# A change to a kernel

A Trainium2 kernel in raw Bass. Each change is traced through the code before it is run; then its result is given, and at the end why.

## The inputs

From the reference program:

~~~python
kernel_name = 'mk_adj_preln_d1_adj_r2_a1190a'
_drawn_inputs = setup_inputs
def setup_inputs(seed: int=0):
    np.random.seed(seed)
    _w = jnp.asarray
    def _rec_inputs():
        import jax
        import jax.numpy as jnp
        _gk = jax.random.key(seed)
        x = -0.0005207 + 1.001 * jax.random.normal(jax.random.fold_in(_gk, 1), (4096, 128), jnp.float32)
        _a = jax.random.bernoulli(jax.random.fold_in(_gk, 2), 0.00195312, (4096, 4096))
        _a = jnp.logical_or(_a, jnp.eye(4096, dtype=bool))
        _af = _a.astype(jnp.float32)
        _af = _af * jax.random.uniform(jax.random.fold_in(_gk, 3), (4096, 4096), jnp.float32, 0.05, 1)
        adj = _af
        return (x, adj)
    x, adj = _rec_inputs()
    def _L0_gnn_setup():
        import jax, jax.numpy as jnp
        import numpy as np
        D_IN = 128
        D_ATTN = 64
        STEPS = 2
        TOP_P = 0.9
        TAU = 1.0
        LN_EPS = 1e-05
        N_NODES = 4096
        def _top_p_attention(X, W1, W2, W3):
            q = X @ W1.T @ W2.T
            k = X @ W3.T
            logits = q @ k.T / TAU
            probs = jax.nn.softmax(logits, axis=-1)
            idx = jnp.argsort(-probs, axis=-1)
            sp = jnp.take_along_axis(probs, idx, axis=-1)
            cs = jnp.cumsum(sp, axis=-1)
            keep_sorted = cs - sp < TOP_P
            rows = jnp.arange(probs.shape[0])[:, None]
            mask = jnp.zeros(probs.shape, dtype=bool).at[rows, idx].set(keep_sorted)
            A = probs * mask
            return A / jnp.maximum(A.sum(-1, keepdims=True), 1e-12)
        key = jax.random.key(seed)
        ks = jax.random.split(key, 8)
        N, d, da, steps = (N_NODES, D_IN, D_ATTN, STEPS)
        X = jax.random.normal(ks[0], (N, d), dtype=jnp.float32)
        S = jax.random.uniform(ks[1], (N, N), dtype=jnp.float32)
        W1 = jax.random.normal(ks[2], (da, d), dtype=jnp.float32) / np.sqrt(d)
        W2 = jax.random.normal(ks[3], (da, da), dtype=jnp.float32) / np.sqrt(da)
        W3 = jax.random.normal(ks[4], (da, d), dtype=jnp.float32) / np.sqrt(d)
        U1 = jax.random.normal(ks[5], (steps, d, d), dtype=jnp.float32) / np.sqrt(d)
        U2 = jax.random.normal(ks[6], (steps, d, d), dtype=jnp.float32) / np.sqrt(d)
        ln_g = jnp.ones((d,), dtype=jnp.float32)
        ln_b = jnp.zeros((d,), dtype=jnp.float32)
        return {'X': X, 'S': S, 'W1': W1, 'W2': W2, 'W3': W3, 'U1': U1, 'U2': U2, 'ln_g': ln_g, 'ln_b': ln_b}
    _L0_gnn_all = _L0_gnn_setup()
    _L0_gnn_in = {k: v for k, v in _L0_gnn_all.items() if k in ('W1', 'W2', 'W3', 'U1', 'U2', 'ln_g', 'ln_b')}
    del _L0_gnn_all
    return {'x': x, 'adj': adj, 'L0_gnn_W1': _L0_gnn_in['W1'], 'L0_gnn_W2': _L0_gnn_in['W2'], 'L0_gnn_W3': _L0_gnn_in['W3'], 'L0_gnn_U1': _L0_gnn_in['U1'], 'L0_gnn_U2': _L0_gnn_in['U2'], 'L0_gnn_ln_g': _L0_gnn_in['ln_g'], 'L0_gnn_ln_b': _L0_gnn_in['ln_b']}
def setup_inputs(seed=0):
    import zlib
    import numpy as np
    out = dict(_drawn_inputs(seed))
    spreads = {'L0_gnn_ln_g': (1.0, 0.2), 'L0_gnn_ln_b': (0.0, 0.1)}
    factors = {}
    for name, (base, spread) in spreads.items():
        noise = np.random.default_rng([zlib.crc32(name.encode()), seed]).standard_normal(out[name].shape)
        drawn = base * np.exp(spread * noise) if base else spread * noise
        out[name] = jnp.asarray(drawn.astype(out[name].dtype))
    for name, factor in factors.items():
        out[name] = (out[name] * factor).astype(out[name].dtype)
    return out
~~~

## The kernel

This version passes the check below. Parts that the changes do not touch are left out, as marked.

~~~python
import math
from contextlib import ExitStack
import concourse.bass as bass
from concourse import mybir
F32 = mybir.dt.float32
BF16 = mybir.dt.bfloat16
I32 = mybir.dt.int32
U8 = mybir.dt.uint8
ALU = mybir.AluOpType
ACT = mybir.ActivationFunctionType
AX = mybir.AxisListType
P = 128
STEPS = 2
TOP_P = 0.9
LN_EPS = 1e-5
BANK = 512
BISECTIONS = 42
ROUND = 4e-6
EVALS = (1, 2)
GUESS = ((-14.8658, -0.6017, -0.04, -0.0704, 1.6025),
         (-12.0063, -0.1983, 0.487, -0.7893, 1.3023))
SAMPLE = 1024
AHEAD = (18.0, 17.0)
AHEAD_AGAIN = 14.0
SHRINK = 5.0
FEW = 30.0
PIECES = 16
ROUNDS = 6
def program(nc, x, adj_t, w1, w2_t, w3_t, u1_t, u2_t, ln_g, ln_b, eye, out):
    N, D = x.shape
    DA = w1.shape[0]
    NT = N // P
    LN2 = math.log(2.0)
    LOG_NODES = math.log(N / math.sqrt(2 * math.pi))
    PAIRS = NT // 2
    CHUNK = 2 * BANK
    NC = N // CHUNK
    NB = N // BANK
    JC = 4
    AB = 4
    AC = NT // JC
    FILLS = NB + (PAIRS - 1) * (2 * NB + 2) + NB + 2
    xa_dram = nc.dram_tensor("xa_next", [N, D], F32, kind="Internal").ap()
    xf_dram = nc.dram_tensor("xf_next", [N, D], F32, kind="Internal").ap()
    z_dram = nc.dram_tensor("z_sum", [N, D], F32, kind="Internal").ap()
    def tiled(ap):
        return ap.rearrange("(t p) d -> p t d", p=P)
    with ExitStack() as ctx:
        def sb(name, shape, dt=F32):
            return ctx.enter_context(nc.sbuf_tensor(name, shape, dt))
        def sem(name):
            return ctx.enter_context(nc.semaphore(name))
        ps_logits = ctx.enter_context(nc.psum_tensor("ps_logits", [P, 2, CHUNK], F32))
        ps_turn = ctx.enter_context(nc.psum_tensor("ps_turn", [P, 2, BANK], F32))
        ps_att = ctx.enter_context(nc.psum_tensor("ps_att", [P, BANK], F32))
        ps_adj = ctx.enter_context(nc.psum_tensor("ps_adj", [P, BANK], F32))
        xa = sb("xa", [P, NT, D])
        xf = sb("xf", [P, NT, D])
# ... lines 59 to 91 left out
        MOST = NT - 2
        z_most = logits[:, 0:MOST * D].rearrange("p (t d) -> p t d", d=D)
        squares = probs[:, 0, :].rearrange("p (t d) -> p t d", d=D)
        gain = q_ab[:, 0:2 * D].bitcast(F32)
# ... lines 96 to 114 left out
        def build_tile(tile, tiles=2):
            return probs_t[:, tile:tile + tiles, :].rearrange("p a b -> p (a b)")
# ... lines 117 to 146 left out
        eval_ready = sem("eval_ready")
        turn_full = sem("turn_full")
        turn_free = sem("turn_free")
        att_done = sem("att_done")
        att_copied = sem("att_copied")
        adj_done = sem("adj_done")
        adj_copied = sem("adj_copied")
        adj_loaded = [sem(f"adj_loaded{c}") for c in range(AB)]
        adj_used = sem("adj_used")
        adj_summed = sem("adj_summed")
        rows_done = sem("rows_done")
        rows_copied = sem("rows_copied")
        row_inv_ready = sem("row_inv_ready")
        x_pair_ready = sem("x_pair_ready")
        fin_ready = sem("fin_ready")
        z_ready = sem("z_ready")
        z_base_loaded = sem("z_base_loaded")
        stored = sem("stored")
        step_loaded = sem("step_loaded")
        step_done = sem("step_done")
        dve_seq = sem("dve_seq")
        pool_seq = sem("pool_seq")
        final_loaded = sem("final_loaded")
        final_stat = sem("final_stat")
        shifted = sem("shifted")
        final_ready = sem("final_ready")
        out_stored = sem("out_stored")
        norm_parts = ((z_most, MOST, slice(0, MOST)), (z_pair[:], NT - MOST, slice(MOST, NT)))
        block = ctx.enter_context(nc.Block())
        def fill_base(step, p):
            return FILLS * step + NB + (p - 1) * (2 * NB + 2)
        def pairs(eng, body):
            body(0)
            with eng.Fori(1, PAIRS - 1) as p:
                body(p)
            body(PAIRS - 1)
        def is_first(p):
            return isinstance(p, int) and p == 0
        def is_last(p):
            return isinstance(p, int) and p == PAIRS - 1
        def guesses(step, t):
            return (EVALS[0] + 1) * t if step == 0 else (EVALS[0] + 1) * NT + (EVALS[1] + 1) * t
        def moves(step, t):
            return EVALS[0] * t if step == 0 else EVALS[0] * NT + EVALS[1] * t
        def evals(step, t):
            return 2 * moves(step, t)
        STORES = 3
        def stored_before(step, p):
            return 16 * (STORES * p if step == 0 else STORES * PAIRS + p)
        @block.sync
        def _(sp):
            sp.dma_start(xa[:], tiled(x)).then_inc(loaded_x, 16)
            sp.dma_start(eye_sb[:], eye).then_inc(loaded_w, 16)
            sp.dma_start(w1_sb, w1).then_inc(loaded_w, 16)
# ... lines 201 to 207 left out
            def load_adj(step, p, chunks=range(AC)):
                sp.to_reg(p * (2 * P) * 4)
                n = AC * (PAIRS * step + p)
                for c in chunks:
                    src = adj_t[c * JC * P:(c + 1) * JC * P, bass.ts(p, 2 * P)].rearrange("(j q) i -> q j i", q=P)
                    if not (step == 0 and is_first(p) and c < AB):
                        sp.wait_ge(adj_used, n - AB + c + 1)
                        if step == 0:
                            sp.wait_ge(adj_summed, n - AB + c + 1)
                        elif is_first(p):
                            sp.wait_ge(adj_summed, AC * PAIRS)
                    sp.dma_start(adj_buf[:, c % AB], src).then_inc(adj_loaded[c % AB], 16)
            def rows(ap, p):
                return tiled(ap)[:, bass.ts(p, 2), :]
            def store(step, p):
                sp.to_reg(p * 2 * P * D * 4)
                sp.wait_ge(z_ready, PAIRS * step + p + 1)
                sp.dma_start(rows(z_dram, p), z_pair[:]).then_inc(stored, 16)
                if step == 0:
                    sp.dma_start(rows(xa_dram, p), fin[:, 0, :, D:2 * D]).then_inc(stored, 16)
                    sp.dma_start(rows(xf_dram, p), fin[:, 1, :, D:2 * D]).then_inc(stored, 16)
            def load_base(p):
                sp.to_reg(p * 2 * P * D * 4)
                if not is_first(p):
                    sp.wait_ge(z_ready, PAIRS + p)
                sp.dma_start(z_base, rows(z_dram, p)).then_inc(z_base_loaded, 16)
            for step in range(STEPS):
                def body(p):
                    if step == 1 and not is_first(p):
                        load_base(p - 1)
                    load_adj(step, p, range(AB, AC))
                    if not is_first(p):
                        store(step, p - 1)
                    if not is_last(p):
                        load_adj(step, p + 1, range(AB))
                if step == 0:
                    load_adj(0, 0, range(AB))
                pairs(sp, body)
                if step == 0:
                    load_adj(1, 0, range(AB))
                    store(0, PAIRS - 1)
                    sp.wait_ge(stored, stored_before(1, 0))
                    sp.wait_ge(step_done, 2)
                    sp.dma_start(xa[:], tiled(xa_dram)).then_inc(step_loaded, 16)
                    sp.dma_start(xf[:], tiled(xf_dram)).then_inc(step_loaded, 16)
            load_base(PAIRS - 1)
            sp.wait_ge(adj_done, STEPS * PAIRS)
            sp.dma_start(xf[:], tiled(x)).then_inc(final_loaded, 16)
            sp.wait_ge(logits_ready, STEPS * NT * NC)
            sp.dma_start(gain, ln_g.unsqueeze(0).to_broadcast([P, D])).then_inc(final_loaded, 16)
            sp.dma_start(shift, ln_b.unsqueeze(0).to_broadcast([P, D])).then_inc(final_loaded, 16)
            sp.wait_ge(exp_ready, 2 * STEPS * NT)
            sp.wait_ge(stats_ready, 2 * STEPS * NT)
            sp.wait_ge(stored, stored_before(1, PAIRS - 1))
            sp.dma_start(z_most, tiled(z_dram)[:, 0:MOST, :]).then_inc(final_loaded, 16)
            for half, tiles in enumerate((slice(0, MOST), slice(MOST, NT))):
                sp.wait_ge(final_ready, half + 1)
                sp.dma_start(tiled(out)[:, tiles, :], xf[:, tiles, :]).then_inc(out_stored, 16)
            sp.wait_ge(out_stored, 32)
        @block.tensor
        def _(pe):
            pe.wait_ge(loaded_w, 16 * 11)
            for half in range(2):
                mm = pe.matmul(ps_att[:, half * DA:(half + 1) * DA], w1_sb, w2t_sb, start=True, stop=True)
            mm.then_inc(wq_ready, 1)
            def build_qk(step):
                for g in range(NB):
                    n = NB * step + g
                    if step == 0 and g == 0:
                        pe.wait_ge(normed, 1)
                        pe.wait_ge(w_ready, 1)
                    if step == 1 and g == 0:
                        pe.wait_ge(step_loaded, 32)
                        pe.wait_ge(turn_free, FILLS)
                    turn_x(step, g)
                    if g > 0:
                        product(n - 1)
                product(NB * step + NB - 1)
            def turn_x(step, g):
                n = NB * step + g
                if n >= 2:
                    pe.wait_ge(xt_copied, n - 1)
                for j in range(BANK // P):
                    mm = pe.transpose(ps_turn[:, g % 2, j * P:(j + 1) * P], xa[:, 4 * g + j, :], eye_sb[:])
                mm.then_inc(xt_ready, 1)
            def product(n):
                pe.wait_ge(xt_copied, n + 1)
                if n >= 2:
                    pe.wait_ge(part1_sub, 2 * (n - 1))
                for w, weight in enumerate((wq2, wk2)):
                    mm = pe.matmul(ps_logits[:, n % 2, w * BANK:(w + 1) * BANK], weight[:].rearrange("p a b -> p (a b)"),
                                   x_t[n % 2], start=True, stop=True)
                mm.then_inc(qk_ready, 1)
            def logits_of(step, t, chunks=range(NC)):
                for c in chunks:
                    n = NC * NT * step + NC * t + c
                    if not (isinstance(n, int) and n < 2):
                        pe.wait_ge(logits_taken, n - 1)
                    for b in range(2):
                        dst = ps_logits[:, c % 2, b * BANK:(b + 1) * BANK]
                        cols = slice((2 * c + b) * BANK, (2 * c + b + 1) * BANK)
                        for m, (q, k) in enumerate(((q_ab, k_ab), (q_ab, k_ba), (q_ac, k_ca))):
                            mm = pe.matmul(dst, q[:, bass.ts(t, P)], k[:, cols], start=(m == 0), stop=(m == 2))
                    mm.then_inc(logits_ready, 1)
            def turn(step, t, par, base):
                pe.wait_ge(masked, NT * step + t + 1)
                for f in range(NB):
                    if not (isinstance(base, int) and base + f < 2):
                        pe.wait_ge(turn_free, base + f - 1)
                    for j in range(BANK // P):
                        blk = BANK // P * f + j
                        mm = pe.transpose(ps_turn[:, f % 2, j * P:(j + 1) * P], probs[:, par, blk * P:(blk + 1) * P],
                                          eye_sb[:])
                    mm.then_inc(turn_full, 1)
            def row_sums(p):
                pe.wait_ge(adj_summed, (p + 1) * AC)
                if not is_first(p):
                    pe.wait_ge(att_copied, p)
                for tile in range(2):
                    for m in range(4):
                        mm = pe.matmul(ps_att[:, 2 * P + tile:2 * P + tile + 1], row_acc[:, m, tile * P:(tile + 1) * P],
                                       ones[:], start=(m == 0), stop=(m == 3))
                mm.then_inc(rows_done, 1)
            def att_product(step, p, turned, tiles):
                if 0 in tiles:
                    pe.wait_ge(turn_free, turned)
                    if not (isinstance(p, int) and step == 0 and p == 0):
                        pe.wait_ge(att_copied, PAIRS * step + p)
                for j in tiles:
                    mm = pe.matmul(ps_att[:, 0:2 * P], xa[:, j, :], probs_t[:, j, :], start=(j == 0), stop=(j == NT - 1))
                if NT - 1 in tiles:
                    mm.then_inc(att_done, 1)
            def adj_product(step, p, chunks):
                n = PAIRS * step + p
                for c in chunks:
                    if c == 0 and not (isinstance(n, int) and n == 0):
                        pe.wait_ge(adj_copied, n)
                    pe.wait_ge(adj_loaded[c % AB], (n * (AC // AB) + c // AB + 1) * 16)
                    for j in range(JC):
                        mm = pe.matmul(ps_adj[:, 0:2 * P], xf[:, JC * c + j, :], adj_buf[:, c % AB, j, :],
                                       start=(c == 0 and j == 0), stop=False, skip_group_check=True)
                    mm.then_inc(adj_used, 1)
                if c < AC - 1:
                    return
                pe.wait_ge(x_pair_ready, n + 1)
                for tile in range(2):
                    mm = pe.matmul(ps_adj[:, tile * P:(tile + 1) * P], x_pair[:, tile, :], eye_sb[:], start=False,
                                   stop=(tile == 1), skip_group_check=True)
                mm.then_inc(adj_done, 1)
            def finish(step, p, base):
                n = PAIRS * step + p
                width = 2 * D if step == 0 else D
                for b, (src, ready) in enumerate(((att_t, att_copied), (adj_out_t, adj_copied))):
                    pe.wait_ge(ready, n + 1)
                    pe.wait_ge(turn_free, base + b - 1)
                    for tile in range(2):
                        mm = pe.matmul(ps_turn[:, b, tile * 2 * D:tile * 2 * D + width], src[:, tile * P:(tile + 1) * P],
                                       (u_eye if step == 0 else u_last)[:, b, :], start=True, stop=True)
                    mm.then_inc(turn_full, 1)
            for step in range(STEPS):
                build_qk(step)
                pe.wait_ge(qk_split, NB * (step + 1))
                pe.wait_ge(k_ca_placed, NB * (step + 1))
                pe.wait_ge(k_ba_placed, NB * (step + 1))
                logits_of(step, 0)
                logits_of(step, 1)
                def body(p):
                    if not is_last(p):
                        logits_of(step, 2 * p + 2, range(0, 2))
                    if not is_first(p):
                        base = fill_base(step, p)
                        turn(step, 2 * p - 1, 1, base)
                        if step == 0:
                            row_sums(p - 1)
                        att_product(step, p - 1, base + NB, range(0, 3 * NT // 4))
                    if not is_last(p):
                        logits_of(step, 2 * p + 2, range(2, NC))
                    if not is_first(p):
                        att_product(step, p - 1, base + NB, range(3 * NT // 4, NT))
                    if not is_last(p):
                        logits_of(step, 2 * p + 3, range(0, 2))
                    turn(step, 2 * p, 0, FILLS * step if is_first(p) else base + NB)
                    adj_product(step, p, range(0, AC // 2))
                    if not is_first(p):
                        finish(step, p - 1, base + 2 * NB)
                    adj_product(step, p, range(AC // 2, 3 * AC // 4))
                    if not is_last(p):
                        logits_of(step, 2 * p + 3, range(2, NC))
                    adj_product(step, p, range(3 * AC // 4, AC))
                pairs(pe, body)
                base = fill_base(step, PAIRS)
                turn(step, NT - 1, 1, base)
                if step == 0:
                    row_sums(PAIRS - 1)
                att_product(step, PAIRS - 1, base + NB, range(NT))
                finish(step, PAIRS - 1, base + NB)
                pe.drain().then_inc(step_done, 1)
        @block.scalar
        def _(act):
            act.wait_ge(squared, 1)
            act.activation(logits[:], xa[:].rearrange("p t d -> p (t d)"), ACT.Square).then_inc(squared, 1)
            act.wait_ge(squared, 3)
            act.activation(stat[:, 3, :], stat[:, 2, :], ACT.Sqrt).then_inc(squared, 1)
            act.wait_ge(wq_ready, 1)
            act.activation(wq2[:].rearrange("p a b -> p (a b)"), ps_att[:, 0:2 * DA], ACT.Copy).then_inc(w_ready, 1)
            def build_qk(step):
                first, end = NB * step, NB * (step + 1)
                lo, hi = slice(0, DA), slice(DA, 2 * DA)
                take_x(first)
                for n in range(first, end):
                    if n + 1 < end:
                        take_x(n + 1)
                    i = n % 2
                    act.wait_ge(qk_ready, n + 1)
                    if n >= 2:
# ... lines 423 to 435 left out
            def take_x(n):
                act.wait_ge(xt_ready, n + 1)
                if n >= 2:
                    act.wait_ge(qk_ready, n - 1)
                act.activation(x_t[n % 2], ps_turn[:, n % 2, :], ACT.Copy).then_inc(xt_copied, 1)
            def sample(step, t, par):
                n = NT * step + t
                sampled = unused[:, 0:SAMPLE]
                act.wait_ge(max_ready, n + 1)
                if not (isinstance(n, int) and n == 0):
                    act.wait_ge(eval_ready, evals(step, t))
                act.activation(sampled, logits[:, 0:SAMPLE], ACT.Copy, accum_out=raw[:, par, 0:1])\
                    .then_inc(stats_ready, 1)
                act.wait_ge(stats_ready, 2 * n + 1)
                act.activation(sampled, logits[:, 0:SAMPLE], ACT.Square, bias=neg_max[:, par:par + 1],
                               accum_out=raw[:, par, 1:2]).then_inc(stats_ready, 1)
            def exp_of(par, half):
                cols = slice(half * (N // 2), (half + 1) * (N // 2))
                act.activation(probs[:, par, cols], logits[:, cols], ACT.Exp, bias=neg_max[:, par:par + 1],
                               accum_out=half_mass[:, par, half:half + 1]).then_inc(exp_ready, 1)
            def measure(step, t, par, between=None):
                for m in range(EVALS[step]):
# ... lines 458 to 461 left out
                    if m == 0:
                        act.wait_ge(exp_ready, 2 * (NT * step + t + 1))
                        act.wait_ge(stats_ready, 2 * (NT * step + t + 1))
                    else:
                        act.wait_ge(eval_ready, 2 * n)
                    act.activation(unused[:], probs[:, par, :], ACT.Relu, scale=-1.0, bias=point[:, par, 0:1],
                                   accum_out=raw[:, par, 2:3]).then_inc(eval_ready, 1)
                    act.wait_ge(density_ready, n + 1)
                    act.activation(point[:, par, 1:4], expo[:, par, 1:4], ACT.Exp).then_inc(nodes_ready, 1)
                    act.wait_ge(eval_ready, 2 * n + 1)
                    act.activation(unused[:], probs[:, par, :], ACT.Sign, scale=-1.0, bias=point[:, par, 0:1],
                                   accum_out=raw[:, par, 3:4]).then_inc(eval_ready, 1)
                    if m == 0 and between:
                        between()
            def take_turned(base, par, fills=range(NB)):
                for f in fills:
                    act.wait_ge(turn_full, base + f + 1)
                    act.activation(probs_t[:, 4 * f:4 * f + 4, par * P:(par + 1) * P],
                                   ps_turn[:, f % 2, :].rearrange("p (j i) -> p j i", i=P),
                                   ACT.Copy).then_inc(turn_free, 1)
            def copy_adj(step, p):
                n = PAIRS * step + p
                act.wait_ge(adj_done, n + 1)
                if not (isinstance(n, int) and n == 0):
                    act.wait_ge(turn_full, fill_of_finish(step, p - 1))
                act.activation(adj_out_t[:], ps_adj[:, 0:2 * P], ACT.Copy).then_inc(adj_copied, 1)
            def fill_of_finish(step, p):
                if isinstance(p, int) and p < 0:
                    return FILLS * step
                return fill_base(step, p + 1) + 2 * NB + 2
            def copy_att(step, p):
                n = PAIRS * step + p
                act.wait_ge(att_done, n + 1)
                if step == 0:
                    if not (isinstance(p, int) and p == 0):
                        act.wait_ge(row_inv_ready, p)
                    act.activation(row_sum[:], ps_att[:, 2 * P:2 * P + 2], ACT.Copy).then_inc(rows_copied, 1)
                act.activation(att_t[:], ps_att[:, 0:2 * P], ACT.Copy).then_inc(att_copied, 1)
            def take_finished(step, p, base, b):
                width = 2 * D if step == 0 else D
                act.wait_ge(turn_full, base + b + 1)
                if b == 0:
                    act.wait_ge(masked, NT * step + 2 * p + 2)
                    if not (step == 0 and isinstance(p, int) and p == 0):
                        act.wait_ge(stored, stored_before(step, p))
                        act.wait_ge(z_ready, PAIRS * step + p)
                elif step == 0:
                    act.wait_ge(row_inv_ready, p + 1)
                inv = kept_inv if b == 0 else row_inv
                for tile in range(2):
                    last = act.activation(fin[:, b, tile, 0:width], ps_turn[:, b, tile * 2 * D:tile * 2 * D + width],
                                          ACT.Copy, scale=inv[:, bass.ds(2 * p + tile, 1)])
                    last.then_inc(fin_ready, 1)
                act.drain().then_inc(turn_free, 1)
            def square(half):
                act.wait_ge(final_stat, 4 * half + 1)
                z, _, tiles = norm_parts[half]
                act.activation(squares[:, tiles, :], z, ACT.Square).then_inc(final_stat, 1)
            def root(half):
                act.wait_ge(final_stat, 4 * half + 3)
                tiles = norm_parts[half][2]
                act.activation(stat[:, 3, tiles], stat[:, 2, tiles], ACT.Sqrt).then_inc(final_stat, 1)
            for step in range(STEPS):
# ... lines 525 to 527 left out
                act.wait_ge(k_ba_placed, NB * (step + 1))
                before_exp = (range(NB), range(0)) if step == 0 else (range(NB // 2), range(NB // 2, NB))
                sample(step, 0, 0)
                exp_of(0, 0)
# ... lines 532 to 534 left out
                def body(p):
                    base = fill_base(step, p)
                    for half in range(2):
                        if not is_first(p):
                            take_turned(base, 1, before_exp[half])
                        exp_of(1, half)
                    measure(step, 2 * p + 1, 1, None if is_first(p) else lambda: copy_adj(step, p - 1))
                    if not is_first(p):
                        copy_att(step, p - 1)
                    if not is_last(p):
                        sample(step, 2 * p + 2, 0)
                    for half in range(2):
                        take_turned(FILLS * step if is_first(p) else base + NB, 0, before_exp[half])
                        if not is_last(p):
                            exp_of(0, half)
                    if not is_last(p):
                        measure(step, 2 * p + 2, 0)
                        sample(step, 2 * p + 3, 1)
                    if not is_first(p):
                        take_finished(step, p - 1, base + 2 * NB, 0)
                        take_finished(step, p - 1, base + 2 * NB, 1)
# ... lines 556 to 568 left out
        def _(pool):
# ... lines 570 to 576 left out
            def sum_rows(p, chunks):
                for c in chunks:
                    if c == 0 and not is_first(p):
                        pool.wait_ge(rows_done, p)
                    pool.wait_ge(adj_loaded[c % AB], (p * (AC // AB) + c // AB + 1) * 16)
                    if c == 0:
                        pool.tensor_tensor(row_acc[:], adj_buf[:, c], no_row, ALU.add).then_inc(adj_summed, 1)
                    else:
                        pool.wait_ge(adj_summed, p * AC + c)
                        pool.tensor_tensor(row_acc[:], row_acc[:], adj_buf[:, c % AB], ALU.add)\
                            .then_inc(adj_summed, 1)
            def add_z(step, p):
                n = PAIRS * step + p
                restart()
                pool.wait_ge(fin_ready, 4 * (n + 1))
                if not (step == 0 and isinstance(p, int) and p == 0):
                    pool.wait_ge(stored, stored_before(step, p))
                link(pool.tensor_tensor(z_pair[:], fin[:, 0, :, 0:D], fin[:, 1, :, 0:D], ALU.add))
                if step == 0:
                    pool.tensor_tensor(z_pair[:], z_pair[:], xa[:, bass.ts(p, 2), :], ALU.add).then_inc(z_ready, 1)
                else:
                    pool.wait_ge(z_base_loaded, (p + 1) * 16)
                    pool.tensor_tensor(z_pair[:], z_pair[:], z_base, ALU.add).then_inc(z_ready, 1)
            links = [0]
            def link(ins):
                links[0] += 1
                ins.then_inc(pool_seq, 1)
                pool.wait_ge(pool_seq, links[0])
            def restart():
                pool.sem_clear(pool_seq)
                links[0] = 0
            mul, add, sub, low, high = ALU.mult, ALU.add, ALU.subtract, ALU.min, ALU.max
            def density(par):
                mean, inv_var, base, tilt, qi, q = (g[:, par, i:i + 1] for i in range(6))
                x, log_n, minus_x_log_n, minus_log_n = (expo[:, par, i:i + 1] for i in range(4))
                link(pool.tensor_scalar(qi, x, mean, inv_var, sub, mul))
                link(pool.tensor_scalar(q, x, mean, qi, sub, mul))
                link(pool.tensor_scalar(q, q, -0.5, base, mul, add))
                link(pool.tensor_scalar(log_n, q, 0.0, None, high))
                link(pool.tensor_scalar(minus_log_n, log_n, -1.0, None, mul))
                link(pool.tensor_scalar(minus_x_log_n, minus_log_n, x, None, sub))
                pool.sem_inc(density_ready, 1)
                link(pool.tensor_scalar(tilt, qi, 0.5, -0.5, mul, add))
            def first_guess(step, t, par):
                n = NT * step + t
                mean, inv_var, base, log_var, _, var, most = (g[:, par, i:i + 1] for i in range(7))
                mass, x = mass_of[:, par:par + 1], expo[:, par, 0:1]
# ... lines 624 to 629 left out
                link(pool.tensor_scalar(base, mean, mean, None, mul))
                link(pool.tensor_scalar(var, var, 1.0 / SAMPLE, base, mul, sub))
                link(pool.tensor_scalar(var, var, 1e-6, None, high))
                link(pool.tensor_copy(log_var, var.bitcast(I32)))
                link(pool.tensor_scalar(log_var, log_var, log_scale, log_shift, mul, add))
# ... lines 635 to 642 left out
                link(pool.tensor_scalar(x, x, w[4] * log_scale, most, mul, add))
                pool.sem_inc(guess_ready, 1)
                density(par)
                link(pool.tensor_scalar(most, mass, TOP_P - 1.0, None, mul))
            def next_guess(step, t, par, m):
                last = m == EVALS[step] - 1
                n = moves(step, t) + m
                tilt, most, slope, offset, x0, n0, sign0, move, scale, grown, few, twice = (
                    g[:, par, i:i + 1] for i in (3, 6, 7, 8, 9, 10, 11, 12, 13, 14, 15, 16))
                cut, nodes, inv_mass, inv_n = (point[:, par, i:i + 1] for i in range(4))
                relu, sign = raw[:, par, 2:3], raw[:, par, 3:4]
                x = expo[:, par, 0:1]
                restart()
                pool.wait_ge(nodes_ready, n + 1)
                link(pool.tensor_tensor(slope, inv_n, halves[:], mul))
                link(pool.tensor_scalar(offset, inv_n, (AHEAD[step] if last else 0.0) - N / 2.0, None, mul))
                if last:
                    link(pool.tensor_scalar(twice, nodes, 2.0, None, mul))
                if m > 0:
                    link(pool.tensor_scalar(x0, x0, x, 0.5, sub, mul))
                    link(pool.tensor_scalar(x0, n0, nodes, x0, add, mul))
                    link(pool.tensor_scalar(x0, x0, -1.0, x0, mul, high))
                    link(pool.tensor_scalar(x0, x0, 2.0, 2.0 * SHRINK, mul, add))
                else:
                    link(pool.tensor_scalar(x0, x, 0.0, None, add))
                    link(pool.tensor_scalar(n0, nodes, 0.0, None, add))
                pool.wait_ge(eval_ready, 2 * n + 1)
                link(pool.tensor_tensor(move, relu, most, sub))
                link(pool.tensor_scalar(offset, move, inv_mass, offset, mul, add))
                pool.wait_ge(eval_ready, 2 * n + 2)
                link(pool.tensor_tensor(move, sign, slope, mul))
                if last:
                    link(pool.tensor_scalar(move, move, offset, None, add))
                    link(pool.tensor_scalar(few, move, twice, sign, mul, add))
                    link(pool.tensor_scalar(few, few, N + 2.0 * (AHEAD[step] - FEW), 2.0, ALU.is_gt, mul))
                    if m > 0:
                        link(pool.tensor_scalar(scale, sign, sign0, None, sub))
                        link(pool.tensor_scalar(scale, scale, -1.0, scale, mul, high))
                        link(pool.tensor_scalar(scale, scale, 2.0 * SHRINK, None, add))
                        link(pool.tensor_tensor(scale, scale, minus_one[:], ALU.pow))
                        link(pool.tensor_scalar(move, move, scale, x0, mul, mul))
                    link(pool.tensor_scalar(move, move, 1.0, -1.0, low, high))
                else:
                    link(pool.tensor_scalar(move, move, offset, 1.0, add, low))
                    link(pool.tensor_scalar(move, move, -1.0, None, high))
                link(pool.tensor_scalar(grown, move, tilt, 1.0, mul, add))
                link(pool.tensor_scalar(move, move, grown, 0.9, mul, low))
                if not last:
                    link(pool.tensor_scalar(x, move, -0.9, x, high, add))
                    pool.sem_inc(guess_ready, 1)
                    link(pool.tensor_scalar(sign0, sign, 0.0, None, add))
                    density(par)
                else:
                    link(pool.tensor_scalar(move, move, -0.9, None, high))
                    link(pool.tensor_scalar(grown, move, 0.5, 1.0, mul, add))
                    link(pool.tensor_scalar(grown, grown, move, 1.0, mul, add))
                    link(pool.tensor_scalar(top_of[:, par:par + 1], grown, cut, few, mul, high))
                    pool.sem_inc(guess_ready, 1)
            def guess(step, t, par, between=None):
                first_guess(step, t, par)
                if between:
                    between()
                for m in range(EVALS[step]):
                    next_guess(step, t, par, m)
            def place_k(step):
                lo, hi = slice(0, DA), slice(DA, 2 * DA)
                for g in range(NB):
                    n = NB * step + g
                    cols = slice(g * BANK, (g + 1) * BANK)
                    parts = part[n % 2][1]
                    pool.wait_ge(part3_ready, n + 1)
                    pool.tensor_copy(k_ca[lo, cols], parts[2][lo, :])
                    pool.tensor_copy(k_ca[hi, cols], parts[0][hi, :]).then_inc(k_ca_placed, 1)
            for step in range(STEPS):
                place_k(step)
                if step == 0:
                    pool.wait_ge(normed, 2)
                else:
                    pool.wait_ge(step_loaded, 32)
                def body(p):
                    n = PAIRS * step + p
                    if not (isinstance(n, int) and n == 0):
                        pool.wait_ge(adj_done, n)
                    rows_in = xf[:, bass.ts(p, 2), :]
                    pool.tensor_tensor(x_pair[:], rows_in, no_x, ALU.add).then_inc(x_pair_ready, 1)
                    guess(step, 2 * p + 1, 1, (lambda: sum_rows(p, range(0, 2))) if step == 0 else None)
                    if step == 0:
                        sum_rows(p, range(2, 4))
                    if not is_last(p):
                        guess(step, 2 * p + 2, 0)
                    if step == 0:
                        sum_rows(p, range(4, AC))
                    if not is_first(p):
                        add_z(step, p - 1)
                guess(step, 0, 0)
                pairs(pool, body)
                add_z(step, PAIRS - 1)
                pool.wait_ge(z_ready, PAIRS * (step + 1))
                pool.sem_inc(step_done, 1)
            pool.wait_ge(final_loaded, 64)
            pool.tensor_tensor(xf[:], xf[:], shift.unsqueeze(1).to_broadcast([P, NT, D]), ALU.add).then_inc(shifted, 1)
        @block.vector
        def _(dve):
            chain = [0]
            def link(ins):
                chain[0] += 1
                ins.then_inc(dve_seq, 1)
                dve.wait_ge(dve_seq, chain[0])
            def restart():
                dve.sem_clear(dve_seq)
                chain[0] = 0
            def spread(v):
                return v.unsqueeze(2).to_broadcast([P, NT, D])
            dve.wait_ge(loaded_x, 16)
            link(dve.memset(bad[:], 0.0))
            link(dve.tensor_reduce(stat[:, 0, :], xa[:], AX.X, ALU.add))
            link(dve.tensor_scalar(stat[:, 1, :], stat[:, 0, :], 1.0 / D, None, ALU.mult))
            dve.tensor_tensor(xa[:], xa[:], spread(stat[:, 1, :]), ALU.subtract).then_inc(squared, 1)
            dve.wait_ge(squared, 2)
            link(dve.tensor_reduce(stat[:, 0, :], logits[:].rearrange("p (t d) -> p t d", d=D), AX.X, ALU.add))
            dve.tensor_scalar(stat[:, 2, :], stat[:, 0, :], 1.0 / D, LN_EPS, ALU.mult, ALU.add).then_inc(squared, 1)
            dve.wait_ge(squared, 4)
            link(dve.reciprocal(stat[:, 4, :], stat[:, 3, :]))
            link(dve.tensor_tensor(xa[:], xa[:], spread(stat[:, 4, :]), ALU.mult))
            link(dve.tensor_scalar(xa[:], xa[:], 0.0, None, ALU.max))
            dve.tensor_copy(xf[:], xa[:]).then_inc(normed, 1)
            dve.wait_ge(normed, 1)
            dve.sem_inc(normed, 1)
            def build_qk(step):
                lo, hi = slice(0, DA), slice(DA, 2 * DA)
                for g in range(NB):
# ... lines 774 to 780 left out
                    for w in (1, 0):
# ... lines 782 to 785 left out
                        dve.wait_ge(part1_ready, 4 * n + 2 + w + 1)
                        ins = dve.tensor_tensor(part[i][w][2], rest[i][w], part[i][w][1], ALU.subtract)
                        if w == 1:
                            ins.then_inc(part3_ready, 1)
                            dve.tensor_copy(k_ab[hi, cols], part[i][1][1][hi, :])
                        else:
                            link(ins)
                            dve.tensor_copy(q_ab[hi, cols], part[i][0][1][hi, :])
                            dve.tensor_copy(q_ac[hi, cols], part[i][0][2][hi, :]).then_inc(qk_split, 1)
            def taking(step, t, par):
                first = NC * NT * step + NC * t
                def take(c):
                    dve.wait_ge(logits_ready, first + c + 1)
                    if c == 0 and not (isinstance(first, int) and first == 0):
                        dve.wait_ge(exp_ready, 2 * (NT * step + t))
                    dve.tensor_scalar(logits[:, c * CHUNK:(c + 1) * CHUNK], ps_logits[:, c % 2, :], 1.0, None,
                                      ALU.mult, ALU.max, accum_out=chunk_max[:, c:c + 1]).then_inc(logits_taken, 1)
                def maximum():
                    dve.wait_ge(logits_taken, first + NC)
                    dve.tensor_reduce(neg_max[:, par:par + 1], chunk_max[:], AX.X, ALU.max, negate=True)\
                        .then_inc(max_ready, 1)
                return [lambda: take(0), lambda: take(1), lambda: take(2), lambda: take(3), maximum]
            assert NC == 4
            def take_logits(step, t, par):
                for give in taking(step, t, par):
                    give()
            mul, add, sub, is_lt, is_le, is_ge, is_gt = (ALU.mult, ALU.add, ALU.subtract, ALU.is_lt, ALU.is_le,
                                                         ALU.is_ge, ALU.is_gt)
            goal, low, high, mid, mass, up, gate, cut, tail, lack, eighth, over, slack, b1, b2, top, high_lack, lost = (
                s[:, i:i + 1] for i in range(18))
            def all_bad(other=()):
                other = list(other) + [lambda: None] * 5
                def then(instructions, give):
                    for ins in instructions:
                        chain[0] += 1
                        ins.then_inc(dve_seq, 1)
                    give()
                    dve.wait_ge(dve_seq, chain[0])
# ... lines 824 to 830 left out
            def window_cut(e, par):
# ... lines 832 to 840 left out
                chain[0] += 2
                dve.tensor_scalar(high_lack, lack, slack, None, sub).then_inc(dve_seq, 1)
                dve.tensor_scalar(lost, lack, slack, 0.0, add, is_le).then_inc(dve_seq, 1)
                dve.wait_ge(dve_seq, chain[0])
# ... lines 845 to 861 left out
                chain[0] += 1
                dve.tensor_scalar(b1, mass, lack, slack, sub, is_lt).then_inc(dve_seq, 1)
                link(dve.tensor_scalar(b2, mass, cut, high_lack, sub, is_ge))
                link(dve.tensor_scalar(bad[:, 0:1], b1, lost, b2, add, add))
            def window_failed():
                link(dve.tensor_scalar(bad[:, 0:1], b1, lost, None, add))
                link(dve.scalar_tensor_tensor(out=window_tmp[:], in0=window[:], scalar=cut, in1=window[:], op0=is_gt,
                                              op1=mul, accum_out=over))
# ... lines 870 to 905 left out
            def drop_ties(e):
                link(dve.reciprocal(up, cut))
                link(dve.tensor_scalar(gate, lack, over, up, sub, mul))
                link(dve.tensor_scalar(gate, gate, 0.5, 1.0, ALU.max, add))
                link(dve.tensor_scalar(below[:], e, cut, None, ALU.is_equal))
                link(dve.tensor_tensor_scan(below[:], below[:], below[:], 0.0, add, ALU.max))
                link(dve.scalar_tensor_tensor(out=below[:], in0=below[:], scalar=gate, in1=e, op0=is_ge, op1=mul))
                link(dve.scalar_tensor_tensor(out=e, in0=below[:], scalar=cut, in1=e, op0=ALU.not_equal, op1=mul))
# ... lines 914 to 948 left out
            def invert_rows(p):
                restart()
                dve.wait_ge(rows_copied, p + 1)
                link(dve.tensor_scalar(row_tmp[:], row_sum[:], 1.0, None, ALU.add))
                dve.reciprocal(row_inv[:, bass.ts(p, 2)], row_tmp[:]).then_inc(row_inv_ready, 1)
# ... lines 954 to 957 left out
                def body(p):
                    search(step, 2 * p, 0, () if is_last(p) else taking(step, 2 * p + 2, 0))
                    if step == 0 and not is_first(p):
                        invert_rows(p - 1)
                    search(step, 2 * p + 1, 1, () if is_last(p) else taking(step, 2 * p + 3, 1))
# ... lines 963 to 966 left out
            for half, (z, n, tiles) in enumerate(norm_parts):
                def over_rows(v):
                    return v.unsqueeze(2).to_broadcast([P, n, D])
                if half == 0:
                    dve.wait_ge(final_loaded, 64)
                else:
                    dve.wait_ge(z_ready, STEPS * PAIRS)
                link(dve.tensor_reduce(stat[:, 0, tiles], z, AX.X, ALU.add))
                link(dve.tensor_scalar(stat[:, 1, tiles], stat[:, 0, tiles], 1.0 / D, None, ALU.mult))
# ... lines 976 to 984 left out
                if half == 0:
                    dve.wait_ge(shifted, 1)
                dve.tensor_tensor(xf[:, tiles, :], xf[:, tiles, :], z, ALU.add).then_inc(final_ready, 1)
def kernel(x, adj, L0_gnn_W1, L0_gnn_W2, L0_gnn_W3, L0_gnn_U1, L0_gnn_U2, L0_gnn_ln_g, L0_gnn_ln_b):
    import numpy as np
# ... lines 990 to 1004 left out
    args = [nc.dram_tensor(n, a.shape, F32, kind="ExternalInput").ap() for n, a in arrays.items()]
    out = nc.dram_tensor("out", arrays["x"].shape, F32, kind="ExternalOutput").ap()
# ... lines 1007 to 1010 left out
~~~

## The check

Each version is built for the chip and then run in the instruction-level simulator with its race detector on. The run must end, and the outputs must be finite and agree with the reference within bounds. A version can fail by a data race, a semaphore race, a deadlock, NaN or inf, wrong values, a read of memory that it has not written, or a refusal by the build. The simulator fills memory that was never written with NaN and refuses most reads of bytes that still belong to an earlier tile. The race detector takes semaphore waits and drains, with what follows from them, as order. Queue order serves between TensorE's matmuls and transposes, except in the row-tile case below; on another engine it does not order a compute instruction's write after an earlier compute instruction's read, whatever the distance. It also counts as data races, when nothing orders them, two engines on one PSUM bank and 32-partition quadrant, reads included; two matmuls from different row tiles of one tiling mode into one bank and quadrant; and two Pool instructions in which different Q7 cores both read or both write the same 16 partitions, the cores being counted from each operand's start partition. A wait on an engine's compute instruction covers its earlier compute instructions. Most reads of SBUF or PSUM bytes last written under another tensor's name are refused, padding included.

## Change 1, to the kernel above

~~~diff
--- before.py
+++ after.py
@@ -162,8 +162,10 @@
         z_ready = sem("z_ready")
         z_base_loaded = sem("z_base_loaded")
         stored = sem("stored")
-        step_loaded = sem("step_loaded")
-        step_done = sem("step_done")
+        xa_most_loaded = sem("xa_most_loaded")
+        xa_last_loaded = sem("xa_last_loaded")
+        xf_most_loaded = sem("xf_most_loaded")
+        xf_last_loaded = sem("xf_last_loaded")
         dve_seq = sem("dve_seq")
         pool_seq = sem("pool_seq")
         final_loaded = sem("final_loaded")
@@ -245,11 +247,15 @@
                 pairs(sp, body)
                 if step == 0:
                     load_adj(1, 0, range(AB))
+                    sp.wait_ge(stored, stored_before(0, PAIRS - 1))
+                    sp.wait_ge(adj_done, PAIRS)
+                    sp.dma_start(xf[:, 0:MOST, :], tiled(xf_dram)[:, 0:MOST, :]).then_inc(xf_most_loaded, 16)
+                    sp.wait_ge(att_done, PAIRS)
+                    sp.dma_start(xa[:, 0:MOST, :], tiled(xa_dram)[:, 0:MOST, :]).then_inc(xa_most_loaded, 16)
                     store(0, PAIRS - 1)
                     sp.wait_ge(stored, stored_before(1, 0))
-                    sp.wait_ge(step_done, 2)
-                    sp.dma_start(xa[:], tiled(xa_dram)).then_inc(step_loaded, 16)
-                    sp.dma_start(xf[:], tiled(xf_dram)).then_inc(step_loaded, 16)
+                    sp.dma_start(xa[:, MOST:NT, :], tiled(xa_dram)[:, MOST:NT, :]).then_inc(xa_last_loaded, 16)
+                    sp.dma_start(xf[:, MOST:NT, :], tiled(xf_dram)[:, MOST:NT, :]).then_inc(xf_last_loaded, 16)
             load_base(PAIRS - 1)
             sp.wait_ge(adj_done, STEPS * PAIRS)
             sp.dma_start(xf[:], tiled(x)).then_inc(final_loaded, 16)
@@ -277,8 +283,10 @@
                         pe.wait_ge(normed, 1)
                         pe.wait_ge(w_ready, 1)
                     if step == 1 and g == 0:
-                        pe.wait_ge(step_loaded, 32)
+                        pe.wait_ge(xa_most_loaded, 16)
                         pe.wait_ge(turn_free, FILLS)
+                    if step == 1 and g == NB - 1:
+                        pe.wait_ge(xa_last_loaded, 16)
                     turn_x(step, g)
                     if g > 0:
                         product(n - 1)
@@ -371,6 +379,9 @@
                 pe.wait_ge(k_ba_placed, NB * (step + 1))
                 logits_of(step, 0)
                 logits_of(step, 1)
+                if step == 1:
+                    pe.wait_ge(xf_most_loaded, 16)
+                    pe.wait_ge(xf_last_loaded, 16)
                 def body(p):
                     if not is_last(p):
                         logits_of(step, 2 * p + 2, range(0, 2))
@@ -401,7 +412,6 @@
                     row_sums(PAIRS - 1)
                 att_product(step, PAIRS - 1, base + NB, range(NT))
                 finish(step, PAIRS - 1, base + NB)
-                pe.drain().then_inc(step_done, 1)
         @block.scalar
         def _(act):
             act.wait_ge(squared, 1)
@@ -602,6 +612,9 @@
                 links[0] += 1
                 ins.then_inc(pool_seq, 1)
                 pool.wait_ge(pool_seq, links[0])
+            def beside(ins):
+                links[0] += 1
+                ins.then_inc(pool_seq, 1)
             def restart():
                 pool.sem_clear(pool_seq)
                 links[0] = 0
@@ -673,11 +686,12 @@
                 link(pool.tensor_tensor(move, sign, slope, mul))
                 if last:
                     link(pool.tensor_scalar(move, move, offset, None, add))
-                    link(pool.tensor_scalar(few, move, twice, sign, mul, add))
+                    beside(pool.tensor_scalar(few, move, twice, sign, mul, add))
+                    if m > 0:
+                        link(pool.tensor_scalar(scale, sign, sign0, None, sub))
+                        beside(pool.tensor_scalar(scale, scale, -1.0, scale, mul, high))
                     link(pool.tensor_scalar(few, few, N + 2.0 * (AHEAD[step] - FEW), 2.0, ALU.is_gt, mul))
                     if m > 0:
-                        link(pool.tensor_scalar(scale, sign, sign0, None, sub))
-                        link(pool.tensor_scalar(scale, scale, -1.0, scale, mul, high))
                         link(pool.tensor_scalar(scale, scale, 2.0 * SHRINK, None, add))
                         link(pool.tensor_tensor(scale, scale, minus_one[:], ALU.pow))
                         link(pool.tensor_scalar(move, move, scale, x0, mul, mul))
@@ -718,7 +732,8 @@
                 if step == 0:
                     pool.wait_ge(normed, 2)
                 else:
-                    pool.wait_ge(step_loaded, 32)
+                    pool.wait_ge(xf_most_loaded, 16)
+                    pool.wait_ge(xf_last_loaded, 16)
                 def body(p):
                     n = PAIRS * step + p
                     if not (isinstance(n, int) and n == 0):
@@ -737,8 +752,6 @@
                 guess(step, 0, 0)
                 pairs(pool, body)
                 add_z(step, PAIRS - 1)
-                pool.wait_ge(z_ready, PAIRS * (step + 1))
-                pool.sem_inc(step_done, 1)
             pool.wait_ge(final_loaded, 64)
             pool.tensor_tensor(xf[:], xf[:], shift.unsqueeze(1).to_broadcast([P, NT, D]), ALU.add).then_inc(shifted, 1)
         @block.vector
~~~

### Trace

1. The diff, hunk by hunk.
 - Semaphores: `step_loaded` and `step_done` go; `xa_most_loaded`, `xa_last_loaded`, `xf_most_loaded`, `xf_last_loaded` come.
 - SP: the step-1 reload of `xa` and `xf` is split into tiles 0:30 (`MOST` = 32 - 2) before `store(0, 15)`, and tiles 30:32 after it.
 - PE `build_qk`: waits on `xa_most_loaded` at g = 0 and `xa_last_loaded` at g = 7.
 - PE step 1: waits for both xf parts before `body`.
 - PE: the drain with `step_done` goes.
 - Pool: `beside` is new: it increments `pool_seq` and adds to `links[0]` without a wait.
 - Pool `next_guess`: the first `few` becomes `beside`; two `scale` operations move in front of the second `few`, the latter of them as `beside`.
 - Pool step 1: waits for both xf parts.
 - Pool: the `z_ready` wait and `sem_inc(step_done, 1)` go.

2. Semaphores and use counts. Each new semaphore gets one DMA of 16, and every wait on it is for 16. The Trainium skill, on why a DMA increments by 16, says only the full 16 means that all data landed, and these waits ask for that. One DMA per semaphore leaves no mixed increments. No printed wait names `step_loaded` or `step_done` after the change. This closes.

3. Does the early xf load overwrite a read still in progress? Readers in step 0 are `adj_product` on PE and `x_pair` on Pool. SP waits `adj_done` 16. The last `adj_done` follows all of PE's adj matmuls, and PE waited `x_pair_ready` 16 before it, so Pool's read of tiles 30:32 is done too. Closed by `sp.wait_ge(adj_done, PAIRS)`.

4. Is `xf_dram` complete in rows of tiles 0:30? `stored_before(0, 15)` = 16 * 45 = 720. By then SP has issued `store(0, 0)` to `store(0, 14)`, with `store(0, 14)` in `body(15)`: 45 DMAs, all of which must have landed to reach 720. `store(0, 15)` is issued later and cannot contribute. This closes for `xa_dram` as well.

5. Does the early xa load race? PE reads xa in `att_product`, and `att_done` 16 covers that and the earlier transposes. Pool reads `xa[:, bass.ts(p, 2), :]` in `add_z(0, p)`: p = 0 reads tiles 0:2, p = 7 reads 14:16, p = 14 reads 28:30. The stores counted in 720 each waited `z_ready` p + 1, so p through 14 are done. p = 15 reads 30:32, outside the load. The later load of 30:32 waits 16 * 48 = 768, which needs `store(0, 15)`, which waits `z_ready` 16. Closed.

6. Readers after the load. `turn_x(1, g)` reads 4g to 4g+3: g = 0 reads 0:4, g = 6 reads 24:28, g = 7 reads 28:32 after the `xa_last_loaded` wait. `adj_product` and `x_pair` in step 1 follow both xf waits. `add_z(1, p)` uses `z_base`, not xa. Closed.

7. What else did `step_done` order? PE's step-1 transposes write `ps_turn` after `turn_free` FILLS = 8 + 15 * 18 + 8 + 2 = 288, so the last finish has been taken. `product(8)` writes `ps_logits[:, 0]`. PE passed `masked` 32 in the last `turn`, after the DVE had taken the last logits. What may still run is `add_z(0, 15)` and its store, which use `fin`, `z_pair` and xa 30:32. ACT writes `fin` in step 1 only after `stored` 768. Pool writes `z_pair` after that same wait. The placement of `x_t`, `part` and `rest` is in omitted lines, so their overlap cannot be judged. Nothing printed shows a fault here.

8. Can SP's new order deadlock? Before `store(0, 15)` SP waits for `adj_done` 16 and `att_done` 16. In the last pair PE reaches both using `masked`, `turn_free`, `adj_loaded`, `adj_summed`, `att_copied`, `adj_copied` and `x_pair_ready`. Pool's `sum_rows(15)` comes before `add_z(0, 15)`, and no wait among these needs the last store. `finish(0, 15)` is not needed for either. No cycle.

9. Removed end waits on Pool. The last `z_pair` write of step 0 increments `z_ready`, not `pool_seq`, so a later `restart()` clears no pending `pool_seq` increment from it. Before any `z_pair` rewrite Pool waits `stored` 768. At the end of step 1 nobody waited `step_done` for more than 2. Closed.

10. Now `beside`, in the case m = 1 (step 1, `EVALS[1]` = 2, last). Let L be the count before it. `beside(few)` makes L+1. `link(scale = sign - sign0)` makes L+2 and waits for L+2, covering `few`. `beside(scale...)` reads the finished `scale` and makes L+3. `link(few > ...)` reads the finished `few` and waits L+4, covering `scale`. The next link reads `scale` after that. All increments are needed for each wait. This case is ordered.

11. The case m = 0 and last: step 0 has `EVALS[0]` = 1, so `last = m == EVALS[step] - 1` is true at m = 0. Both `if m > 0` blocks are skipped. What remains is:
 `beside(pool.tensor_scalar(few, move, twice, sign, mul, add))`
 `link(pool.tensor_scalar(few, few, N + 2.0 * (AHEAD[step] - FEW), 2.0, ALU.is_gt, mul))`
 The first writes `g[:, par, 15:16]` and makes the count L+1 with no wait. The second reads and writes the same [P, 1] column at once. Its `wait_ge(L+2)` comes only after it is issued. Is there any wait between them? None: `beside` has two statements and neither waits.

12. Does queue order close step 11? Both operands start at partition 0, so each Q7 core touches its own 16 partitions; the skill's cross-core staleness warning is not the matter here. The skill's GPSIMD page says completion of an instruction gates those that wait on its semaphore and does not hold back the next Pool instruction. The check takes waits and drains as order, with queue order granted to TensorE. Nothing here supplies either for Pool, so the write and the following read and write of `few` are unordered. `restart()` or another wait comes too late to order this pair.

13. Trips: `guess(0, 0, 0)` meets it first, before `pairs(pool, body)`; then tiles 1, a middle tile 16, and 31 of step 0 meet it too. It is independent of the schedule, as the pair is adjacent on one queue. `top_of` consumes `few` later, after the link, so a simulator computing in order would still give correct values; the defect is the missing order.

14. Weighing. The reload split is ordered by `stored` 720, `adj_done`, `att_done` and the per-part waits. The reordered `few`/`scale` chain is right for step 1 only, since the `scale` link that served as the wait does not exist in step 0. The forecast is a data race on `few` in the first tile's `next_guess`, ahead of anything in the reload. The remaining doubt is whether the detector counts an adjacent same-core read after write on Pool.

Verdict before the run: it fails with a data race (chance of passing: 10 in 100).

### Result

The version failed with a data race.

~~~text
RaceCondition: Single-core race (core 0)
READ(g) without proper synchronization with prior op WRITE(g) which is Pool instruction #58, but this READ is only synchronized with Pool instructions through #57.
Prior Instruction I-3314 :  PL TensorScalarPtr wait:S[pool_seq]>=9 out=[dt.float32@g_set+15:[[40, 128], [1, 1]]] in=[dt.float32@g_set+12:[[40, 128], [1, 1]], dt.float32@g_set+16:[[40, 128], [1, 1]], dt.float32@raw_set+3:[[8, 128], [1, 1]]] op0=AluOpType.mult reverse0=False op1=AluOpType.add reverse1=False apply_transpose=False is_tensor_scalar_addr=False is_scalar_tensor_tensor=False is_tensor_tensor_scan=False negate_second_output=False  update:S[pool_seq]++1
Current Instruction I-3315 :  PL TensorScalarPtr out=[dt.float32@g_set+15:[[40, 128], [1, 1]]] in=[dt.float32@g_set+15:[[40, 128], [1, 1]], 4072, 2] op0=AluOpType.is_gt reverse0=False op1=AluOpType.mult reverse1=False apply_transpose=False is_tensor_scalar_addr=False is_scalar_tensor_tensor=False is_tensor_tensor_scan=False negate_second_output=False  update:S[pool_seq]++1
~~~

## Trying a fix

Step 11 found it: prior I-3314 (Pool #58) writes `g_set+15`, which is `few`, through `beside`; I-3315 reads it with no wait, synchronized only through #57. Without the `scale` link, step 0 needs `link` on that write; step 1 may keep `beside`.

~~~diff
--- before.py
+++ after.py
@@ -687,5 +687,5 @@
                 if last:
                     link(pool.tensor_scalar(move, move, offset, None, add))
-                    beside(pool.tensor_scalar(few, move, twice, sign, mul, add))
+                    (beside if m > 0 else link)(pool.tensor_scalar(few, move, twice, sign, mul, add))
                     if m > 0:
                         link(pool.tensor_scalar(scale, sign, sign0, None, sub))
~~~

At m = 0 the first `few` now waits for its own `pool_seq` count before the second reads it. At m = 1 the `scale` link still covers it, and the second `few` link covers the other `beside`. Each helper adds one count, so later waits stay exact. The split reload, unreached by the failed run, is the remaining risk: its printed waits hold, but omitted lines place `x_t`, `part` and `rest`. Chance of passing: 85 in 100.

The patched version failed with a data race.

~~~text
RaceCondition: Serialization hazard (Pool instruction with Q7 core 4 reading SBUF partitions 64-79 then Pool instruction with Q7 core 0 reading SBUF partitions 64-79): the earlier instruction is Pool instruction #1513 and engine Pool is only synchronized with Pool instructions through #1512 when the current instruction issues; two Q7 cores both reading, or both writing, the same 16 SBUF partitions at the same time can corrupt data and hang the Pool engine (seen on trn2 hardware). Make the Pool engine wait for the earlier instruction's completion before it issues the current one.
Earlier instruction:
I-3957 :  PL TensorTensor wait:S[pool_seq]>=1 out=[dt.float32@z_pair_set:[[256, 128], [1, 256]]] in=[dt.float32@z_pair_set:[[256, 128], [1, 256]], dt.float32@xa_set+3840:[[4096, 128], [1, 256]]] op=AluOpType.add  update:S[z_ready]++1
Current instruction:
[cut]
~~~

### A second try, on top of the first

The first fault is gone; a second, hidden one shows. #1513 (I-3957) is the last add of `add_z(0, 15)`: `xa_set+3840` is tile 30. The current instruction is cut, but core 0 on partitions 64-79 means an operand starting at 64: in `place_k(1)`, the copy of `parts[0][hi, :]`, hi being 64:128. Core 4 reads those partitions for the add. `part3_ready` 9 descends from `xa_most_loaded`, which needs stores only through p = 14, so it does not cover that add. Change 1 removed `pool.wait_ge(z_ready, PAIRS * (step + 1))`, which did. Step 9 checked counts and rewrites, not cores. A repair can wait for #1513 before `place_k(1)`; restoring that wait alone leaves SP and PE early, whereas waiting for `xa_last_loaded` would also await the store.

~~~diff
--- before.py
+++ after.py
@@ -753,4 +753,5 @@
                 pairs(pool, body)
                 add_z(step, PAIRS - 1)
+                pool.wait_ge(z_ready, PAIRS * (step + 1))
             pool.wait_ge(final_loaded, 64)
             pool.tensor_tensor(xf[:], xf[:], shift.unsqueeze(1).to_broadcast([P, NT, D]), ALU.add).then_inc(shifted, 1)
~~~

Pool waits for `z_ready` 16, then 32, its own adds' full counts, so the add ends before `place_k(1)` issues. The next `z_ready` increment is later on Pool, after the wait, and the wait needs no other engine, so no cycle arises. Remaining risk: step 1 was only just reached, and left-out lines may alias buffers with `fin`, `z_pair` or xa, which `step_done` formerly guarded. Chance of passing: 86 in 100.

The patched version passed the check.

The run confirms that the restored `z_ready` wait removes the second report and that the earlier reload of xa and xf stands, in the simulator; the patched version was not run on a chip. Both hunks cure. The patch gives up change 1's removal of that wait, with the overlap of `add_z(0, 15)` and the first `place_k(1)` copy. After step 1 the wait is more than the reported pair needs: no `place_k` follows.

## Why change 1 failed

The check decides the first fault: waits and drains order Pool instructions, their queue order does not. The original kernel had `link` on the first `few`.

Harm on a chip from the first fault is unclear. The Trainium skill's GPSIMD page says completion does not hold back the next Pool instruction, but its measured stale read concerns different cores. Here both operands start at partition 0, so each core reads partitions that it wrote itself. A chip was not run.

The second fault falls under the check's rule on Q7 cores: two unordered Pool instructions race when different cores both read, or both write, the same 16 partitions, the cores being counted from each operand's start partition. Two reads suffice, so disjoint buffers do not help. This hazard is real on trn2.

The trace in hindsight. The forecast was right on the first fault. Step 11 decided it, by running `next_guess` with m = 0 in step 0. The result settles step 14's doubt: the detector does count an adjacent same-core read after write on Pool.

Step 9 is wrong where it says "Closed" of the removed end waits: it checked `pool_seq`, rewrites of `z_pair` and `step_done`, but not Pool reads whose operands start at different partitions. Step 7 named `add_z(0, 15)` as possibly still running and did not set it against `place_k(1)`, which is printed, so "Nothing printed shows a fault here" is false too. Step 12 did count cores, but only for `few`.

Recounts agree: 720 = 16·45, 768 = 16·48, FILLS = 288, and L+4 at m = 1. Step 7 also left the placement of `x_t`, `part` and `rest` open on omitted lines; the patched version keeps the early reload, and the simulator accepts it.

To carry over. When waits on a Pool chain are dropped because a later linked instruction covers them, run the chain for every compile-time branch and check that the covering instruction is still emitted before the first instruction that reads or overwrites the result or overwrites an operand that the unwaited instruction reads, here at m = 0 with `last` true. When a wait between two Pool phases is dropped, also compare the start partitions of the operands on both sides, reads included.
